# A change to a kernel

A Trainium2 kernel in raw Bass. Each change is traced through the code before it is run; then its result is given, and at the end why.

## The inputs

From the reference program:

~~~python
kernel_name = 'mk_conv_preact_d4_conv_nchw384_r2_411509'
~~~

The reference program's inputs, by name, type and shape:

~~~text
x: float32 [16, 192, 32, 32]
L0_conv_qkv_w: float32 [576, 192]
L0_conv_proj_w: float32 [192, 192]
L0_conv_proj_b: float32 [192]
L1_conv_x_proj_weight: float32 [4, 38, 192]
L1_conv_dt_projs_weight: float32 [4, 192, 6]
L1_conv_dt_projs_bias: float32 [4, 192]
L1_conv_A_logs: float32 [768, 16]
L1_conv_Ds: float32 [768]
L1_conv_ln_weight: float32 [192]
L1_conv_ln_bias: float32 [192]
L2_conv_weight: float32 [192, 1, 3, 3]
L2_conv_bias: float32 [192]
L3_conv_in_proj_w: float32 [844, 192]
L3_conv_conv_w: float32 [448, 1, 3, 3]
L3_conv_conv_b: float32 [448]
L3_conv_dt_bias: float32 [12]
L3_conv_A_log: float32 [12]
L3_conv_D: float32 [12]
L3_conv_norm_w: float32 [384]
L3_conv_norm_b: float32 [384]
L3_conv_out_proj_w: float32 [192, 384]
~~~

## The kernel

This version passes the check below. Parts that the changes do not touch are left out, as marked.

~~~python
from contextlib import ExitStack
import concourse.bass as bass
from concourse import mybir
F32 = mybir.dt.float32
BF16 = mybir.dt.bfloat16
ALU = mybir.AluOpType
ACT = mybir.ActivationFunctionType
AX = mybir.AxisListType
B, C, H, W = 16, 192, 32, 32
L = H * W
HALF = 512
CT = [128, C - 128]
HEADS, DH = 6, 32
K, N, R = 4, 16, 6
TOP = 30
NH, HP, NS = 12, 32, 32
DI = NH * HP
ZT = DI // 128
Q = 128
NCH = L // Q
RP = 2 * 2 * N
STACK = 2 * 32 + 2 * NH
XDW = 2 * (2 * N + R)
RING = 3
PAD = H + 2
SOFTPLUS_LINEAR = 30.0
REPLACED = -3.0e38
def consts():
    import numpy as np
    ch = np.arange(C)
    same = (ch[:, None] // 6 == ch[None, :] // 6).astype(np.float32) / 6
    group = np.zeros((128, 2, 256), np.float32)
# ... lines 33 to 39 stand in the diff
    sel_head = np.zeros((STACK, DI), np.float32)
    for part in range(3):
        for sign in range(2):
            rows = 32 * part + NH * sign + h
            stack[rows, h] = 1
            stack[rows, NH + sign] = 1
        sel_head[32 * part + h] = h[:, None] == np.arange(DI)[None, :] // HP
    i = np.arange(128)
    return {
        "ident": np.eye(128, dtype=np.float32),
        "group": group,
        "ones": np.ones((128, 128), np.float32),
        "sel_y_": sel_y,
        "upper": (i[:, None] <= i[None, :]).astype(np.float32),
        "head_blocks": stack,
        "sel_head": sel_head,
        "mask": np.where(i[:, None] <= i[None, :], 0, -1e30).astype(np.float32),
    }
def build(nc, x, out, wqk, wv, wp, pb, xpw, dtw, dtb, alog, ds, lnw, lnb, cw, cb, wz, wx, wdt,
          mcw, mcb, dtb3, alog3, d3, nw, nb, wo, ident, group, ones, sel_y_, upper, head_blocks,
          sel_head, mask, n_batch=B, phases=4):
    ctx = ExitStack()
    with ctx:
        def sb(name, shape, dt=F32):
            return ctx.enter_context(nc.sbuf_tensor(name, shape, dt))
        sems = []
        def sem(name):
            s = ctx.enter_context(nc.semaphore(name))
            sems.append(s)
            return s
        c_ident = sb("c_ident", [128, 128])
        c_identb = sb("c_identb", [128, 128], BF16)
# ... lines 72 to 78 stand in the diff
        c_mask = sb("c_mask", [128, 128], BF16)
        w_qk = sb("w_qk", [128, 2, 3 * 128])
        w_v = sb("w_v", [128, 2, C])
        w_p = sb("w_p", [128, 2, 256])
        v_pb = sb("v_pb", [128, 2])
        w_xp = sb("w_xp", [128, 2, 2, XDW])
        w_dt = sb("w_dt", [128, 2, 3, 128])
        v_dtb = sb("v_dtb", [128, 6])
        v_na = sb("v_na", [128, K * 24])
        v_ds = sb("v_ds", [128, 2, K])
        v_dsum = sb("v_dsum", [128, 2])
        v_lnw = sb("v_lnw", [128, 2])
        v_lnb = sb("v_lnb", [128, 2])
        v_cw = sb("v_cw", [128, 2, 9])
# ... lines 93 to 104 left out
        w_o = sb("w_o", [128, ZT, C])
# ... lines 106 to 116 left out
        def area(shape, dt=F32):
            n = 1
            for s in shape:
                n *= s
            words = n if dt == F32 else (n + 1) // 2
            v = arena[:, used[0]:used[0] + words]
            used[0] += words
            assert used[0] <= WORDS, used[0]
            if dt != F32:
                v = v.bitcast(dt)
            if len(shape) > 1:
                names = "abcd"[:len(shape)]
                v = v.rearrange(f"p ({' '.join(names)}) -> p {' '.join(names)}",
                                **{n_: s for n_, s in zip(names[1:], shape[1:])})
            return v
        ps = [ctx.enter_context(nc.psum_tensor(f"ps{i}", [128, L], F32)) for i in range(4)]
        dt_d = nc.dram_tensor("scan_dt", [n_batch, K, C, L], F32).ap()
        du_d = nc.dram_tensor("scan_dtu", [n_batch, K, C, L], F32).ap()
        bc_d = nc.dram_tensor("scan_bc", [n_batch, 2, 2 * 2 * N, L], F32).ap()
# ... lines 136 to 141 left out
        s_al = sem("decay_rates_loaded")
        s_at = sem("decay_rates_turned")
        s_na = sem("decay_rates_in_rows")
# ... lines 145 to 147 left out
        with nc.Block() as block:
            loads = []
            def two(dst, src):
                loads.append((dst[0:128, 0], src[0:128]))
                loads.append((dst[0:64, 1], src[128:192]))
            loads += [(c_ident[:], ident), (c_group[:], group), (c_ones[:], ones), (sel_y[:], sel_y_),
# ... lines 154 to 157 left out
            two(w_p[:, :, 0:C], wp)
            two(w_p[:, :, C:256], wp[:, 128:C])
            two(v_pb, pb)
            loads.append((v_pb[64:128, 1], pb[128:192]))
            for g in range(2):
                for i in range(2):
                    at = 2 * N * i
                    two(w_xp[:, :, g, at:at + N], xpw[:, 2 * g, 16 * i:16 * i + N])
                    two(w_xp[:, :, g, at + N:at + 2 * N], xpw[:, 2 * g + 1, 16 * i:16 * i + N])
                    at = 2 * 2 * N + R * i
                    two(w_xp[:, :, g, at:at + R], xpw[:, 2 * g + i, 96:96 + R])
                    loads.append((w_dt[at:at + R, g, i, :], dtw[:, g + 2 * i, 0:128]))
                    loads.append((w_dt[at:at + R, g, 2, 64 * i:64 * i + 64], dtw[:, g + 2 * i, 128:C]))
                    loads.append((v_dtb[:, 3 * g + i], dtb[g + 2 * i, 0:128]))
                    loads.append((v_dtb[64 * i:64 * i + 64, 3 * g + 2], dtb[g + 2 * i, 128:C]))
            for k in range(K):
                loads.append((v_ds[0:128, 0, k], ds[k, 0:128]))
                loads.append((v_ds[0:64, 1, k], ds[k, 128:C]))
# ... lines 176 to 180 left out
            two(w_x, wx)
            two(w_dt3, wdt)
            for t in range(4):
                n = min(128, DI + 2 * NS - 128 * t)
                loads.append((v_mcw[0:n, t], mcw[128 * t:128 * t + n]))
                loads.append((v_mcb[0:n, t], mcb[128 * t:128 * t + n]))
            loads.append((v_mcbC[:], mcb[DI + NS:DI + 2 * NS]))
            loads.append((v_dtb3[:], dtb3.partition_broadcast(128)))
            loads.append((v_na3[:], alog3.partition_broadcast(128)))
            for h in range(NH):
                loads.append((v_d3[HP * (h % 4):HP * (h % 4) + HP, h // 4:h // 4 + 1],
                              d3[h:h + 1].partition_broadcast(HP)))
            for t in range(ZT):
                loads.append((v_nw[:, t], nw[128 * t:128 * t + 128]))
# ... lines 195 to 202 stand in the diff
                        dst = dst.unsqueeze(len(dst.shape))
                    if len(src.shape) < len(dst.shape):
                        src = src.unsqueeze(len(src.shape))
                    queue.dma_start(dst, src).then_inc(done, 16)
# ... lines 207 to 218 stand in the diff
                load(pool, sw, s_ld2)
            @block.scalar
            def _(act):
                act.wait_ge(s_wz, 1)
# ... lines 223 to 237 stand in the diff
                nc.vector.tensor_copy(c_mask[:], mask_f[:, :]).then_inc(s_w, 1)
                nc.vector.tensor_copy(c_selhead[:], selhead_f[0:STACK, :]).then_inc(s_w, 1)
                nc.vector.tensor_scalar(c_mean[:], c_ones[:], 1.0 / C, None, ALU.mult).then_inc(s_w, 1)
                nc.vector.memset(v_eps5[:], 1e-5).then_inc(s_w, 1)
                nc.vector.memset(g_mv[:], 0.0).then_inc(s_w, 1)
                for tap in range(9):
                    nc.vector.tensor_scalar(diag[:, tap, :], c_ident[0:64, 0:64], v_mcw[0:64, 3, tap:tap + 1],
                                            None, ALU.mult).then_inc(s_w, 1)
                for c, m in enumerate(CT):
                    nc.vector.reduce_sum(v_dsum[0:m, c:c + 1], v_ds[0:m, c, :], AX.X).then_inc(s_ds, 1)
                dve.wait_ge(s_we, 2)
                nc.vector.tensor_scalar(v_na[:], v_na[:], -1.0, None, ALU.mult).then_inc(s_w, 1)
                nc.vector.tensor_scalar(v_na3[:], v_na3[:], -1.0, None, ALU.mult).then_inc(s_w, 1)
        g_stat = sem("group_stats_ready")
# ... lines 252 to 256 left out
        def norm_stats(h, x_in=X):
            for t, n in enumerate(CT):
                nc.vector.bn_stats(g_st[0:n, t, h, :], x_in[0:n, t, HALF * h:HALF * h + HALF]).then_inc(g_dve, 1)
        def norm_dve(dve, u, writes, x_in=X, begun=False, room=None, rows_of=CT):
# ... lines 261 to 263 left out
            for t, n in enumerate(CT):
# ... lines 265 to 267 left out
            nc.vector.tensor_tensor(g_mv[:, :, 2], g_mv[:, :, 0], g_mv[:, :, 0], ALU.mult).then_inc(g_stat, 1)
# ... lines 269 to 273 left out
            nc.vector.tensor_tensor(g_t[:, :, 3], g_t[:, :, 0], g_t[:, :, 0], ALU.mult).then_inc(g_dve, 1)
# ... lines 275 to 281 left out
            for m in range(2):
                for t, n in enumerate(rows_of):
# ... lines 284 to 286 left out
                    nc.vector.tensor_scalar(dst[:, rows, :], src[:, rows, :], g_t[0:n, t, 0:1], g_t[0:n, t, 2:3],
                                            ALU.subtract, ALU.mult).then_inc(g_xn, 1)
        def norm_pe(pe, u):
            pe.wait_ge(g_stat, u + 1)
            for t in range(2):
                for s, m in enumerate(CT):
# ... lines 293 to 345 left out
        def attn_sp(sp):
            where = {"QM": QM, "QL": QL, "KM": KM, "KL": KL, "HI": HI, "MI": MI, "LO": LO}
            for t in range(PAIRS):
                for part, ready in (("HI", a_qkc), ("MI", a_mi), ("LO", a_lo)):
                    for k in range(2):
                        for h in (2 * t, 2 * t + 1):
                            i, r = place(h, k)
                            sp.wait_ge(ready, i + 1)
                            for dst, at, src in PARTS[k]:
                                if src == part:
                                    sp.dma_start(where[dst][DH * at:DH * at + DH, h, :],
# ... lines 357 to 364 left out
        def attn_pe(pe):
            def project(i, P):
                for h in range(2):
                    pe.wait_ge(g_xn, 2 * (h + 1))
                    for c, m in enumerate(CT):
# ... lines 370 to 372 left out
            def values(j):
                if j % 4 == 0:
                    pe.wait_ge(a_rs, j // 4 + 1)
                for c, m in enumerate(CT):
                    mm = nc.tensor.matmul(ps[j // 4][:, 256 * (j % 4):256 * (j % 4) + C],
# ... lines 378 to 452 left out
            for c, kk in enumerate(CT):
                for m in range(2):
                    pe.wait_ge(a_o, 4 * (PAIRS - 1) + (2 * m + 2 if c == 1 else 0))
                    for o, n in enumerate((128, 128)):
# ... lines 457 to 460 left out
        def attn_act(act):
            def high(i):
                act.wait_ge(a_qk, i + 1)
                nc.scalar.activation(HI[:, i, :], ps[i][:], ACT.Copy).then_inc(a_qkc, 1)
            def middle(i):
                act.wait_ge(a_rs, i + 1)
                nc.scalar.activation(MI[:, i, :], RS[:, i, :], ACT.Copy).then_inc(a_mi, 1)
# ... lines 468 to 471 left out
            for g in range(2):
                act.wait_ge(a_v, g + 1)
                nc.scalar.activation(V[:, 4 * g:4 * g + 4, :, 0:DH],
                                     ps[g][:].rearrange("p (j c) -> p j c", j=4)[:, :, 0:C].rearrange(
                                         "p j (h d) -> p j h d", d=DH), ACT.Copy).then_inc(a_vc, 1)
            def guard(t):
                act.wait_ge(a_r, t + 1)
                for e in range(2):
                    nc.scalar.activation(QL[2 * DH:REST, 2 * t + e, :], ps[3][64 * e + 32:64 * e + 33, :], ACT.Copy,
                                         scale=-1.0).then_inc(a_rc, 1)
            guard(0)
            for t in range(PAIRS):
                for j in range(NCH):
                    if NCH * t + j >= 2:
                        act.wait_ge(a_pv, NCH * t + j - 1)
                    for e in range(2):
                        act.wait_ge(a_st, 2 * (NCH * t + j) + e + 1)
                        nc.scalar.activation(PT[:, 2 * (j % 2) + e, :], ps[e][:], ACT.Exp, scale=DH ** -0.5).then_inc(a_e, 1)
# ... lines 490 to 496 left out
                nc.scalar.activation(OC[:, :], ps[2][:], ACT.Copy).then_inc(a_oc, 1)
        def attn_dve(dve, b):
# ... lines 499 to 501 left out
            def maxima(t, both):
                for i in range(2 * NCH * t, 2 * NCH * (t + 1)):
# ... lines 504 to 508 left out
                    if t == 2:
# ... lines 510 to 514 left out
                        if k in (2, 4):
                            dve.wait_ge(a_rd, k)
                            scale(0, k // 2 - 1)
# ... lines 518 to 525 left out
            for m in range(2):
                for o, n in enumerate((128, 128)):
# ... lines 528 to 536 left out
        def scale(t, m):
            cols = slice(HALF * m, HALF * m + HALF)
            for e in range(2):
                h, r = 2 * t + e, 64 * e
                nc.vector.tensor_tensor(OA[DH * (h % 4):DH * (h % 4) + DH, h // 4, cols], OC[r:r + 32, cols],
                                        RD[r + 32:r + 64, cols], ALU.mult).then_inc(a_o, 1)
        def divide(dve, t):
            dve.wait_ge(a_oc, t + 1)
            for m in range(2):
                invert(slice(HALF * m, HALF * m + HALF))
                dve.wait_ge(a_rd, 4 + 2 * (t - 1) + m + 1)
                scale(t, m)
        used[0] = 0
        XT = area([2, L])
        XD = area([2, L])
        DT = area([6, L])
        DU = area([6, L])
        Bb = area([K, L])
        Cb = area([K, L])
        dtr = area([RING, L])
        dur = area([RING, L])
        bu = area([2, L])
        hs = area([2, L])
        YA = area([2, L])
        hc = [DT[:, 0, :], DT[:, 1, :], DT[:, 2, :], DU[:, 0, :], DU[:, 1, :], DU[:, 2, :]]
        RSTD = bu[:, 0, :]
        m_t = sem("scan_transposed_ready")
        m_xd = sem("scan_xdbl_psum_ready")
        m_xc = sem("scan_xdbl_copied")
        m_dtp = sem("scan_dt_psum_ready")
        m_cl = sem("scan_dt_clamped")
        m_e = sem("scan_dt_exp")
        m_ln = sem("scan_dt_log")
        m_dt = sem("scan_dt_ready")
        m_dup = sem("scan_dtu_ready_by_pool")
        m_dud = sem("scan_dtu_ready_by_vector")
        m_w = [sem(f"scan_rows_in_dram_{s}") for s in range(2)]
        m_bl = [sem(f"scan_b_block_loaded_{k}") for k in range(K)]
        m_cl_ = [sem(f"scan_c_block_loaded_{k}") for k in range(K)]
        m_dtl = [sem(f"scan_dt_block_loaded_{i}") for i in range(RING)]
        m_dul = [sem(f"scan_dtu_block_loaded_{i}") for i in range(RING)]
        m_bp = sem("scan_b_block_in_psum")
        m_da = sem("scan_decay")
        m_buv = sem("scan_input_by_vector")
        m_bup = sem("scan_input_by_pool")
        m_h = sem("scan_state")
        m_hc = sem("scan_product")
        m_y = sem("scan_products_summed")
        m_ev = sem("scan_group_taken")
        m_mu = sem("scan_mean_ready")
        m_ce = sem("scan_centred")
        m_sq = sem("scan_squares_ready")
        m_va = sem("scan_var_ready")
        m_sd = sem("scan_std_ready")
        m_rs = sem("scan_rstd_ready")
        m_n = sem("scan_normalised")
# ... lines 593 to 613 stand in the diff
            else:
                eng.wait_ge(m_buv, inputs_by_vector(i))
        DT_PS = (2, 3, 0, 1, 2, 3)
        def source(u):
            s, v = u // 3, u % 3
            return (XN, XT)[s][:, 0 if v < 2 else 1, :]
        def scan_pe(pe):
            for s in range(2):
                if s == 1:
                    pe.wait_ge(m_t, 2)
                for h in range(2):
                    if s == 0:
                        pe.wait_ge(g_xn, 4 + 2 * (h + 1))
                    for c, m in enumerate(CT):
# ... lines 628 to 631 left out
            for u in range(6):
                s, v = u // 3, u % 3
                pe.wait_ge(m_xc, (1, 1, 1, 2, 2, 2)[u])
                if u >= 4:
                    pe.wait_ge(m_dt, u - 3)
                for h in range(2):
                    mm = nc.tensor.matmul(ps[DT_PS[u]][:, HALF * h:HALF * h + HALF], w_dt[RP:XDW, s, v, :],
                                          XD[RP:XDW, s, HALF * h:HALF * h + HALF], start=True, stop=True)
                mm.then_inc(m_dtp, 1)
            pe.wait_ge(m_dt, 6)
            for n in range(NSTEP // BATCH):
                pe.wait_ge(m_hc, BATCH * (n + 1))
                g = STEPS[BATCH * n][0]
                if g > 0 and BATCH * n == GROUP_END[g - 1] + 1:
                    pe.wait_ge(m_ev, g)
                seen = {st[3] for st in STEPS[GROUP_END[g - 1] + 1 if g else 0:BATCH * n]}
# ... lines 648 to 654 stand in the diff
                        fresh.add(q)
                mm.then_inc(m_y, 1)
            for src, ready, each, done, P in ((YA, m_ev, 0, m_mu, ps[0]), (hs, m_sq, 2, m_va, ps[1])):
                for h in range(2):
                    pe.wait_ge(ready, 4 if src is YA else 2 + each * h)
                    for c, m in enumerate(CT):
                        mm = nc.tensor.matmul(P[:, HALF * h:HALF * h + HALF], c_mean[0:m, :],
# ... lines 662 to 667 stand in the diff
                for v in range(3):
                    u = 3 * s + v
                    sp.wait_ge(m_dt, u + 1)
                    if v < 2:
                        sp.dma_start(dt_d[b, s + 2 * v, 0:128, :], DT[:, u, :]).then_inc(m_w[s], 16)
                    else:
                        for i in range(2):
                            sp.dma_start(dt_d[b, s + 2 * i, 128:C, :], DT[64 * i:64 * i + 64, u, :]).then_inc(m_w[s], 16)
                    if u % 2 == 0:
                        sp.wait_ge(m_dup, u // 2 + 1)
                    else:
                        sp.wait_ge(m_dud, u // 2 + 1)
                    if v < 2:
                        sp.dma_start(du_d[b, s + 2 * v, 0:128, :], DU[:, u, :]).then_inc(m_w[s], 16)
# ... lines 682 to 706 stand in the diff
                nc.scalar.activation(XT[:, c, :].rearrange("p (w h) -> p w h", h=H),
                                     XN[:, c, :].rearrange("p (h w) -> p w h", w=W), ACT.Copy).then_inc(m_t, 1)
            for s in range(2):
                act.wait_ge(m_xd, s + 1)
                nc.scalar.activation(XD[0:XDW, s, :], ps[s][0:XDW, :], ACT.Copy).then_inc(m_xc, 1)
            for u in range(6):
                act.wait_ge(m_cl, u + 1)
                nc.scalar.activation(DT[:, u, :], DT[:, u, :], ACT.Exp).then_inc(m_e, 1)
                act.wait_ge(m_e, u + 1)
# ... lines 716 to 733 stand in the diff
                    act.wait_ge(m_ce, 2 * h + c + 1)
                    nc.scalar.activation(hs[0:m, c, halves[h]], YA[0:m, c, halves[h]], ACT.Square).then_inc(m_sq, 1)
            for h in range(2):
                act.wait_ge(m_va, h + 1)
                nc.scalar.activation(RSTD[:, halves[h]], ps[1][:, halves[h]], ACT.Ln, bias=v_eps5[:]).then_inc(m_sd, 1)
            for h in range(2):
                act.wait_ge(m_sd, h + 1)
                nc.scalar.activation(RSTD[:, halves[h]], RSTD[:, halves[h]], ACT.Exp, scale=-0.5).then_inc(m_rs, 1)
            for h in range(2):
                for c, m in enumerate(CT):
                    act.wait_ge(m_n, 2 * h + c + 1)
                    nc.scalar.activation(YA[0:m, c, halves[h]], YA[0:m, c, halves[h]], ACT.Gelu, bias=v_lnb[0:m, c:c + 1],
                                         scale=v_lnw[0:m, c:c + 1]).then_inc(m_ge, 1)
        def scan_dve(dve):
# ... lines 748 to 755 left out
            def times_u(u):
                dve.wait_ge(m_dt, u + 1)
                nc.vector.tensor_tensor(DU[:, u, :], DT[:, u, :], source(u), ALU.mult).then_inc(m_dud, 1)
# ... lines 759 to 769 left out
            softplus(4)
            softplus(5)
            times_u(5)
            def taken(g):
                last = GROUP_END[g] // BATCH + 1
                dve.wait_ge(m_y, last)
                c = g % 2
                n = CT[c]
                if g < 2:
                    nc.vector.scalar_tensor_tensor(YA[0:n, c, :], XN[0:n, c, :], v_dsum[0:n, c:c + 1], ps[3][0:n, :],
                                                   ALU.mult, ALU.add).then_inc(m_ev, 1)
                else:
                    dve.wait_ge(m_ev, g - 1)
                    y = YA[0:n, c, :].rearrange("p (h w) -> p h w", w=W)
# ... lines 784 to 796 stand in the diff
                    dve.wait_ge(m_hc, i - 1)
                o = slice(None, None, -1) if k >= 2 else slice(None)
                nc.vector.tensor_tensor_scan(hs[:, i % 2, o], ps[2][:, o], bu[:, i % 2, o], 0.0, ALU.mult,
                                             ALU.add).then_inc(m_h, 1)
                for g_ in range(3):
                    if i == GROUP_END[g_] + 3:
                        taken(g_)
            taken(3)
            halves = [slice(HALF * h, HALF * h + HALF) for h in range(2)]
            for h in range(2):
                dve.wait_ge(m_mu, h + 1)
                for c, m in enumerate(CT):
                    nc.vector.tensor_tensor(YA[0:m, c, halves[h]], YA[0:m, c, halves[h]], ps[0][0:m, halves[h]],
                                            ALU.subtract).then_inc(m_ce, 1)
            for h in range(2):
                dve.wait_ge(m_rs, h + 1)
                for c, m in enumerate(CT):
                    dve.wait_ge(m_sq, 2 * h + c + 1)
                    nc.vector.tensor_tensor(YA[0:m, c, halves[h]], YA[0:m, c, halves[h]], RSTD[0:m, halves[h]],
                                            ALU.mult).then_inc(m_n, 1)
            for h in range(2):
                for c, m in enumerate(CT):
                    dve.wait_ge(m_ge, 2 * h + c + 1)
                    nc.vector.tensor_tensor(X[0:m, c, halves[h]], X[0:m, c, halves[h]], YA[0:m, c, halves[h]],
                                            ALU.add).then_inc(m_x, 1)
                if h == 0:
                    dve.wait_ge(m_x, 2)
                    norm_stats(0)
        def scan_pool(pool):
            for u in (0, 2, 4):
                pool.wait_ge(m_dt, u + 1)
                if u >= 3:
# ... lines 829 to 849 stand in the diff
        S = [area([2, L]) for _ in range(2)]
        M8 = area([2, 5, 8])
        XPv = XP.rearrange("p t (h w) -> p t h w", w=PAD)
        k_z = sem("conv_border_cleared")
        k_cd = sem("conv_taps_ready")
        k_s = sem("conv_psum_ready")
        k_sc = sem("conv_scores_ready")
        k_m = sem("topk_steps")
        k_x = sem("conv_added")
        def conv_pe(pe):
            pe.wait_ge(g_xn, 12)
            pe.wait_ge(k_z, 1)
            pe.wait_ge(k_cd, 9)
            for h in range(2):
# ... lines 864 to 872 left out
        def conv_pool(pool):
            pool.wait_ge(m_y, NSTEP // BATCH)
            pool.wait_ge(m_ev, 4)
            pool.memset(XP[:, :, :], 0.0).then_inc(k_z, 1)
            for tap in range(9):
                pool.tensor_scalar(CD[:, tap, :], c_ident[:], v_cw[:, 0, tap:tap + 1], 1.0,
                                   ALU.mult, ALU.mult).then_inc(k_cd, 1)
        def conv_dve(dve):
# ... lines 881 to 888 left out
            step(nc.vector.tensor_scalar(acc, XPv[0:64, 1, 0:H, 0:W], v_cw[0:64, 1, 0:1], v_cb[0:64, 1:2],
                                         ALU.mult, ALU.add))
            for tap in range(1, 9):
                step(nc.vector.scalar_tensor_tensor(acc, XPv[0:64, 1, tap // 3:tap // 3 + H, tap % 3:tap % 3 + W],
                                                    v_cw[0:64, 1, tap:tap + 1], acc, ALU.mult, ALU.add))
            for t, n in ((1, CT[1]), (0, CT[0])):
# ... lines 895 to 903 left out
                step(nc.vector.scalar_tensor_tensor(
                    S[1][0:n, t, :].rearrange("p (h w) -> p h w", w=W), S[0][0:n, t, :].rearrange("p (h w) -> p h w", w=W),
                    REPLACED, XPv[0:n, t, 1:1 + H, 1:1 + W], ALU.is_equal, ALU.mult))
# ... lines 907 to 1000 left out
        def mix_pe(pe):
            def project(s):
# ... lines 1003 to 1007 left out
                for h in range(2):
                    pe.wait_ge(g_xn, 12 + 2 * (h + 1))
                    for c, m in enumerate(CT):
# ... lines 1011 to 1013 left out
            for s in range(5):
                project(s)
                if s == 2:
                    for j in range(NCH):
                        for c, m in enumerate(CT):
# ... lines 1019 to 1048 left out
            def exponents(c):
# ... lines 1050 to 1054 left out
                for g in range(3):
# ... lines 1056 to 1058 left out
                    mm = nc.tensor.matmul(P, c_identb[:], c_mask[:].unsqueeze(1).to_broadcast([128, 4, Q]),
# ... lines 1060 to 1069 left out
            def out_proj(h):
                if h == 0:
                    pe.wait_ge(b_exc, NCH)
                for t in range(ZT):
                    pe.wait_ge(b_gz, ZT * h + t + 1)
                    for o, n in enumerate(CT):
# ... lines 1076 to 1085 left out
            for c in range(NCH):
# ... lines 1087 to 1116 left out
                if c < NCH // 2:
                    if c >= 1:
                        pe.wait_ge(b_zhc, c)
                    for k, m in enumerate(CT):
# ... lines 1121 to 1132 left out
        def mix_act(act):
            act.wait_ge(b_z, 2)
            def projected(s):
# ... lines 1136 to 1138 left out
                if i < 4:
                    nc.scalar.activation(CPv[0:n, i, 1:1 + H, 1:1 + W], ps[p][0:n, :].rearrange(
                        "p (h w) -> p h w", w=W), ACT.Copy).then_inc(b_zc, 1)
                else:
                    nc.scalar.activation(Z[:, i - 4, :], ps[p][:], ACT.Copy).then_inc(b_zc, 1)
# ... lines 1144 to 1146 left out
            nc.scalar.activation(e_t[:, :], e_t[:, :], ACT.Exp).then_inc(b_d3, 1)
# ... lines 1148 to 1151 left out
            nc.scalar.activation(csp[0:STACK, :], ps[2][0:STACK, :], ACT.Copy).then_inc(b_hi, 1)
            act.wait_ge(b_res, 1)
            nc.scalar.activation(csp[32:64, :], csres[32:64, :], ACT.Copy).then_inc(b_mid, 1)
            nc.scalar.activation(csmid[64:STACK, :], csres[64:STACK, :], ACT.Copy).then_inc(b_mid, 1)
# ... lines 1156 to 1165 left out
            nc.scalar.activation(dte[:, :], dte[:, :], ACT.Exp).then_inc(b_dec, 1)
            nc.scalar.activation(dec[:, :], dec[:, :], ACT.Exp).then_inc(b_dec, 1)
            def decays(c):
# ... lines 1169 to 1171 left out
                nc.scalar.activation(EX[:, c % 2, 0:L], ps[0][:], ACT.Exp)
                nc.scalar.activation(EX[:, c % 2, L:L + HALF], ps[1][:, 0:HALF], ACT.Exp).then_inc(b_exc, 1)
# ... lines 1174 to 1178 left out
            def scale(h):
# ... lines 1180 to 1182 left out
                nc.scalar.activation(rs[:, :], ps[1][:, HALF:L], ACT.Ln, bias=v_eps5[:], scale=C / DI).then_inc(b_sd, 1)
                act.wait_ge(b_sd, 2 * h + 1)
                nc.scalar.activation(rs[:, :], rs[:, :], ACT.Exp, scale=-0.5).then_inc(b_sd, 1)
            decays(0)
            for c in range(NCH):
# ... lines 1188 to 1190 left out
                nc.scalar.activation(ECS[:, c % 2, :], ps[3][:, HALF:HALF + DI], ACT.Exp).then_inc(b_ec, 1)
                if c + 1 < NCH:
                    decays(c + 1)
                if 1 <= c <= NCH // 2:
                    act.wait_ge(b_zh, c)
                    nc.scalar.activation(Z[:, 1 + (c - 1) // 2, half((c - 1) % 2)], ps[1][:, HALF:L],
                                         ACT.Copy).then_inc(b_zhc, 1)
                if c == NCH // 2 + 1:
                    squares(0)
                if c == NCH // 2 + 2:
                    scale(0)
            squares(1)
            scale(1)
        def blocks(eng, c, done):
            eng.tensor_tensor(csb[0:STACK, c % 2, :].rearrange("p (h q) -> p h q", q=Q),
                              csi[0:STACK, tokens(c)].unsqueeze(1).to_broadcast([STACK, NH, Q]),
                              c_heads[:, 0:NH].unsqueeze(2).to_broadcast([STACK, NH, Q]), ALU.mult).then_inc(done, 1)
        def image_rows(t, lo, hi, tap):
            return CPv[:, t, lo + tap // 3:hi + tap // 3, tap % 3:tap % 3 + W]
        def convolve(t, taps, lo=0):
            dve = nc.vector
            acc = XC[:, t, :].rearrange("p (h w) -> p h w", w=W)[:, lo:H, :]
            for tap in taps:
                src, w = image_rows(t, lo, H, tap), v_mcw[:, t, tap:tap + 1]
                if tap == 0:
                    dve.tensor_scalar(acc, src, w, None, ALU.mult).then_inc(b_tap, 1)
                else:
                    dve.wait_ge(b_tap, 8 * t + tap)
                    dve.scalar_tensor_tensor(acc, src, w, acc, ALU.mult, ALU.add).then_inc(
                        b_xv if tap == 8 else b_tap, 1)
        def convolve_pool(pool):
            acc = XC[:, 2, :].rearrange("p (h w) -> p h w", w=W)[:, 0:POOL_ROWS, :]
            for tap in range(9):
# ... lines 1224 to 1226 left out
                pool.tensor_scalar(dst, image_rows(2, 0, POOL_ROWS, tap), v_mcw[:, 2, tap:tap + 1], 1.0,
                                   ALU.mult, ALU.mult).then_inc(b_xm, 1)
# ... lines 1229 to 1233 left out
        def mix_dve(dve):
            def heads(v):
                return v.unsqueeze(2).to_broadcast([v.shape[0], NH, HP])
# ... lines 1237 to 1239 left out
            bias = v_dtb3[:].unsqueeze(1).to_broadcast([128, NCH, NH])
# ... lines 1241 to 1250 left out
            na = v_na3[:].unsqueeze(1).to_broadcast([128, NCH, NH])
            da3 = dAT.rearrange("p (c h) -> p c h", h=NH)
            nc.vector.tensor_tensor(da3, dtT[:, :, :], na, ALU.mult).then_inc(b_da, 1)
            dve.wait_ge(b_da, 1)
            dve.wait_ge(b_z, 3)
            for sign in range(2):
                for p in range(3):
                    at = 32 * p + NH * sign
                    nc.vector.tensor_scalar(dAR[:, :, at:at + NH], da3, 1.0 - 2.0 * sign, None,
                                            ALU.mult).then_inc(b_da, 1)
# ... lines 1261 to 1272 left out
            for dst, own, ones_ in ((csi, NH, NH + 1), (csl, NH + 1, NH)):
                nc.vector.tensor_scalar(dst[0:STACK, :], csp[0:STACK, :], c_heads[:, own:own + 1],
                                        c_heads[:, ones_:ones_ + 1], ALU.mult, ALU.add).then_inc(b_st, 1)
# ... lines 1276 to 1279 left out
            def scaled_x(c):
# ... lines 1281 to 1284 left out
                nc.vector.tensor_tensor(XDT[:, c % 2, :].rearrange("p (h q) -> p h q", q=HP),
                                        ps[3][:, 0:DI].rearrange("p (h q) -> p h q", q=HP), heads(dtT[:, c, :]),
                                        ALU.mult).then_inc(b_xdt, 1)
            def attention(c):
# ... lines 1289 to 1291 left out
                nc.vector.tensor_tensor(att, att, ps[3][:, DI:DI + Q].unsqueeze(1).to_broadcast([128, NH, Q]),
                                        ALU.mult).then_inc(b_att, 1)
            def centre(h):
                y = Y[:, :, half(h)]
                dve.wait_ge(b_mu, h + 1)
                nc.vector.scalar_tensor_tensor(y, ps[1][:, HALF:L].unsqueeze(1).to_broadcast([128, ZT, HALF]),
                                               -C / DI, y, ALU.mult, ALU.add).then_inc(b_ce, 1)
            def finish(h):
                dve.wait_ge(b_sd, 2 * h + 2)
                dve.wait_ge(b_sq, h + 1)
                for t in range(ZT + 1):
                    if t < ZT:
                        y = Y[:, t, half(h)]
                        nc.vector.scalar_tensor_tensor(y, y, v_nw[:, t:t + 1], rs[:, :], ALU.mult,
                                                       ALU.mult).then_inc(b_n, 1)
                    if t >= 1:
                        y = Y[:, t - 1, half(h)]
                        dve.wait_ge(b_n, ZT * h + t)
                        nc.vector.scalar_tensor_tensor(y, y, v_nb[:, t - 1:t], Z[:, t - 1, half(h)], ALU.add,
                                                       ALU.mult).then_inc(b_gz, 1)
            def added(h):
                for o, n in enumerate(CT):
# ... lines 1314 to 1318 left out
            for c in range(NCH):
                if c >= 1:
                    dve.wait_ge(b_pr, c)
                nc.vector.tensor_tensor(st_t[0:32, :].rearrange("p (h q) -> p h q", q=HP),
                                        prev[0:32, c % 2, :].rearrange("p (h q) -> p h q", q=HP),
                                        heads(dec[0:32, NH * c:NH * c + NH]), ALU.mult).then_inc(b_pd, 1)
                dve.wait_ge(b_ec, c + 1)
                nc.vector.tensor_tensor(t1[:, :], ps[2][:, 0:DI], ECS[:, c % 2, :], ALU.mult).then_inc(b_y1, 1)
# ... lines 1327 to 1340 left out
                for t in range(ZT):
                    y = Y[:, t, tokens(c)]
                    ins = nc.vector.scalar_tensor_tensor(y, XC[:, t, tokens(c)], v_d3[:, t:t + 1], y, ALU.mult, ALU.add)
# ... lines 1344 to 1354 left out
        def mix_pool(pool):
# ... lines 1356 to 1363 left out
            for c in range(NCH):
# ... lines 1365 to 1371 left out
                pool.tensor_tensor(XW[:, c % 2, :].rearrange("p (h q) -> p h q", q=HP),
                                   XDT[:, c % 2, :].rearrange("p (h q) -> p h q", q=HP),
                                   dte[:, NH * c:NH * c + NH].unsqueeze(2).to_broadcast([128, NH, HP]),
                                   ALU.mult).then_inc(b_xw, 1)
        done, dones = [(a_x, 4), (m_x, 4), (k_x, 2), (b_x, 4)][phases - 1]
        with nc.Block() as block:
            @block.sync
            def _(sp):
                for c, m in enumerate(CT):
                    sp.dma_start(XI[0:m, c, :], x[0, 128 * c:128 * c + m, :]).then_inc(s_x, 16)
                sp.dma_start(XI[64:128, 1, :], x[0, 128:C, :]).then_inc(s_x, 16)
                sp.sem_inc(s_out, 1)
        with nc.Fori(0, n_batch) as b:
            with nc.Block() as block:
                @block.sync
                def _(sp):
                    attn_sp(sp)
                    sp.wait_ge(a_x, 4)
                    for c, m in enumerate(CT):
                        sp.dma_start(XI[0:m, c, :], x[b + 1, 128 * c:128 * c + m, :]).then_inc(s_x, 16)
                    sp.dma_start(XI[64:128, 1, :], x[b + 1, 128:C, :]).then_inc(s_x, 16)
# ... lines 1393 to 1395 left out
                    for c, m in enumerate(CT):
                        sp.dma_start(out[b, 128 * c:128 * c + m, :], X[0:m, c, :]).then_inc(s_out, 16)
                @block.tensor
                def _(pe):
# ... lines 1400 to 1412 left out
                def _(act):
# ... lines 1414 to 1425 left out
                def _(dve):
# ... lines 1427 to 1442 left out
                def _(pool):
# ... lines 1444 to 1451 left out
            for i, s in enumerate(sems):
                engines[i % len(engines)].sem_clear(s)
            nc.all_engine_barrier()
        with nc.Block() as block:
            @block.sync
            def _(sp):
                sp.wait_ge(s_x, 48 * (n_batch + 1))
                sp.wait_ge(s_out, 32 * n_batch + 1)
def layout(inp):
    import numpy as np
    f = {k: np.ascontiguousarray(v) for k, v in inp.items()}
    wqkv = f["L0_conv_qkv_w"].T
    def stacks(xp):
        o = np.zeros((C, K, 102), xp.dtype)
        for s in range(K):
            g, j = s // 2, s % 2
            for part in range(3):
                for i in range(2):
                    at = 32 * part + 16 * i
                    o[:, s, at:at + N] = xp[:, g + 2 * i, R + N * j:R + N * j + N]
# ... lines 1472 to 1475 left out
    d = {
        "x": np.concatenate([f["x"], f["x"][:1]]).reshape(B + 1, C, L),
        "wqk": np.concatenate([wqkv[:, :128], wqkv[:, C:C + 128], wqkv[:, 128:C], wqkv[:, C + 128:2 * C]], 1), "wv": wqkv[:, 2 * C:],
# ... lines 1479 to 1481 left out
        "dtb": f["L1_conv_dt_projs_bias"], "alog": f["L1_conv_A_logs"].reshape(K, C, N),
        "ds": f["L1_conv_Ds"].reshape(K, C), "lnw": f["L1_conv_ln_weight"], "lnb": f["L1_conv_ln_bias"],
        "cw": f["L2_conv_weight"].reshape(C, 9), "cb": f["L2_conv_bias"],
# ... lines 1485 to 1489 left out
    return {k: np.ascontiguousarray(v) for k, v in d.items()}
def kernel(**inputs):
    import numpy as np
# ... lines 1493 to 1499 left out
    args["out"] = nc.dram_tensor("out_x", (B, C, L), F32, kind="ExternalOutput").ap()
    build(nc, **args)
    r = run_bass_kernel_spmd(nc, [arrays], core_ids=[0])
    return r.results[0]["out_x"].reshape(B, C, H, W)
~~~

## The check

Each version is built for the chip and then run in the instruction-level simulator with its race detector on. The run must end, and the outputs must be finite and agree with the reference within bounds. A version can fail by a data race, a semaphore race, a deadlock, NaN or inf, wrong values, a read of memory that it has not written, or a refusal by the build. The simulator fills memory that was never written with NaN and refuses most reads of bytes that still belong to an earlier tile.

## Change 1, to the kernel above

~~~diff
--- before.py
+++ after.py
@@ -33,7 +33,7 @@
     group[:, 0, :C] = same[:128]
     group[:64, 1, :C] = same[128:]
     group[:, :, C:] = group[:, :, 128:C]
-    sel_y = (np.arange(128)[:, None, None] % 8 + 8 * np.arange(4)[None, :, None]
+    sel_y = (np.arange(128)[:, None, None] // 8 + 16 * np.arange(2)[None, :, None]
              == np.arange(32)[None, None, :]).astype(np.float32)
     h = np.arange(NH)
     stack = np.zeros((STACK, NH + 2), np.float32)
@@ -72,7 +72,7 @@
         c_group = sb("c_group", [128, 2, 256])
         c_ones = sb("c_ones", [128, 128])
         c_mean = sb("c_mean", [128, 128])
-        sel_y = sb("sel_y", [128, 4, 32])
+        sel_y = sb("sel_y", [128, 2, 32])
         c_upper = sb("c_upper", [128, 128])
         c_heads = sb("c_heads", [STACK, NH + 2])
         c_selhead = sb("c_selhead", [STACK, DI], BF16)
@@ -195,8 +195,8 @@
                 loads.append((v_nb[:, t], nb[128 * t:128 * t + 128]))
                 loads.append((w_o[:, t], wo[128 * t:128 * t + 128]))
             hw, hw2, sw = loads[0::3], loads[1::3], loads[2::3]
-            alog_f = area([K, C // 8, N])
-            alog_t = area([N, K * C // 8])
+            alog_f = area([K, C // 16, N])
+            alog_t = area([8, 2 * K * C // 16])
             def load(queue, part, done):
                 for dst, src in part:
                     if len(dst.shape) < len(src.shape):
@@ -207,12 +207,12 @@
             @block.sync
             def _(sp):
                 for k in range(K):
-                    sp.dma_start(alog_f[0:8, k], alog[k].rearrange("(j d) n -> d j n", d=8)).then_inc(s_al, 16)
+                    sp.dma_start(alog_f[0:16, k], alog[k].rearrange("(j d) n -> d j n", d=16)).then_inc(s_al, 16)
                 sp.wait_ge(s_wz, 1)
                 load(sp, hw, s_ld)
-                sp.wait_ge(s_at, 1)
-                for n in range(N):
-                    sp.dma_start(v_na[8 * n:8 * n + 8, :], alog_t[0:8, n, :]).then_inc(s_na, 16)
+                sp.wait_ge(s_at, 2)
+                for d in range(16):
+                    sp.dma_start(v_na[8 * d:8 * d + 8, :], alog_t[d:d + 1, :, :]).then_inc(s_na, 16)
             @block.gpsimd
             def _(pool):
                 pool.wait_ge(s_wz, 1)
@@ -223,15 +223,17 @@
                 load(act, hw2, s_ld)
                 act.wait_ge(s_ld, 16 * (len(hw) + len(hw2)))
                 act.wait_ge(s_ld2, 16 * len(sw))
-                act.wait_ge(s_na, 16 * N)
+                act.wait_ge(s_na, 16 * 16)
                 nc.scalar.activation(v_na[:], v_na[:], ACT.Exp).then_inc(s_we, 1)
                 nc.scalar.activation(v_na3[:], v_na3[:], ACT.Exp).then_inc(s_we, 1)
             @block.vector
             def _(dve):
                 nc.vector.memset(w_dt[RP:XDW, :, :, :], 0.0).then_inc(s_wz, 1)
                 dve.wait_ge(s_al, 16 * K)
-                nc.vector.tensor_copy(alog_t[0:8].rearrange("d n m -> d m n"),
-                                      alog_f[0:8].rearrange("d k j n -> d (k j) n")).then_inc(s_at, 1)
+                for f in range(2):
+                    nc.vector.tensor_copy(alog_t[0:16].rearrange("d n (m f) -> d m f n", f=2)[:, :, f, :],
+                                          alog_f[0:16].rearrange("d k j (f n) -> d (k j) f n", f=2)[:, :, f, :]).then_inc(
+                                              s_at, 1)
                 dve.wait_ge(s_ld, 16 * (len(hw) + len(hw2)))
                 dve.wait_ge(s_ld2, 16 * len(sw))
                 nc.vector.tensor_copy(c_identb[:], c_ident[:]).then_inc(s_w, 1)
@@ -593,21 +595,29 @@
         m_ge = sem("scan_gelu_ready")
         m_x = sem("scan_added")
         STEPS = []
+        RUNS = []
         for g, (s, c) in enumerate(((0, 0), (0, 1), (1, 0), (1, 1))):
-            for r in range(4):
-                for k in (s, s + 2):
+            for k in (s, s + 2):
+                RUNS.append((len(STEPS), k))
+                for r in range(2):
                     for q in range(4 if c == 0 else 2):
-                        STEPS.append((g, k, 16 * c + 4 * q + r, q, r))
+                        for f in range(2):
+                            STEPS.append((g, k, 8 * c + 2 * q + r, q, r, f))
         NSTEP = len(STEPS)
         GROUP_END = [max(i for i, st in enumerate(STEPS) if st[0] == g) for g in range(4)]
         BATCH = 4
         NHC = len(hc)
         def on_pool(i):
-            return i % 3 == 2
+            return i % 3 == 0
         def inputs_by_pool(i):
             return sum(on_pool(j) for j in range(i + 1))
         def inputs_by_vector(i):
             return i + 1 - inputs_by_pool(i)
+        def wait_inputs(eng, i):
+            if inputs_by_pool(i):
+                eng.wait_ge(m_bup, inputs_by_pool(i))
+            if inputs_by_vector(i):
+                eng.wait_ge(m_buv, inputs_by_vector(i))
         def wait_input(eng, i):
             if on_pool(i):
                 eng.wait_ge(m_bup, inputs_by_pool(i))
@@ -648,7 +658,7 @@
                 for h in range(2):
                     fresh = set(seen)
                     for i in range(BATCH * n, BATCH * n + BATCH):
-                        _, _, _, q, r = STEPS[i]
+                        _, _, _, q, r, _ = STEPS[i]
                         mm = nc.tensor.matmul(ps[3][32 * q:32 * q + 32, HALF * h:HALF * h + HALF], sel_y[:, r, :],
                                               hc[i % NHC][:, HALF * h:HALF * h + HALF], start=q not in fresh,
                                               stop=not any(st[0] == g and st[3] == q for st in STEPS[i + 1:]))
@@ -662,6 +672,21 @@
                                               src[0:m, c, HALF * h:HALF * h + HALF], start=(c == 0), stop=(c == 1))
                     mm.then_inc(done, 1)
         def scan_sp(sp, b):
+            def blocks_of(s, k):
+                if s == 1:
+                    last = RUNS[2 + k // 2 + 1][0] - 1
+                    wait_inputs(sp, last)
+                    sp.wait_ge(m_bp, 2 * (3 + k // 2))
+                for f in range(2):
+                    at = 2 * N * (k // 2) + 8 * f
+                    sp.dma_start(Bb[:, 2 * (k // 2) + f, :], bc_d[b, s, at:at + 8, :].unsqueeze(0).to_broadcast(
+                        [16, 8, L])).then_inc(m_bl[k], 16)
+                if s == 1:
+                    sp.wait_ge(m_hc, last + 1)
+                for f in range(2):
+                    at = 2 * N * (k // 2) + N + 8 * f
+                    sp.dma_start(Cb[:, 2 * (k // 2) + f, :], bc_d[b, s, at:at + 8, :].unsqueeze(0).to_broadcast(
+                        [16, 8, L])).then_inc(m_cl_[k], 16)
             for s in range(2):
                 sp.wait_ge(m_xc, s + 1)
                 sp.dma_start(bc_d[b, s, :, :], XD[0:RP, s, :]).then_inc(m_w[s], 16)
@@ -682,25 +707,28 @@
                     else:
                         for i in range(2):
                             sp.dma_start(du_d[b, s + 2 * i, 128:C, :], DU[64 * i:64 * i + 64, u, :]).then_inc(m_w[s], 16)
-            for i in range(NSTEP):
-                g, k, j, _, _ = STEPS[i]
-                s = g // 2
-                if i in (0, GROUP_END[1] + 1):
-                    sp.wait_ge(m_w[s], 9 * 16)
-                    for d in (s, s + 2):
-                        at = 2 * N * (d // 2)
-                        sp.dma_start(Bb[:, d, :], bc_d[b, s, at:at + N, :].unsqueeze(1).to_broadcast(
-                            [N, 8, L])).then_inc(m_bl[d], 16)
-                        sp.dma_start(Cb[:, d, :], bc_d[b, s, at + N:at + 2 * N, :].unsqueeze(1).to_broadcast(
-                            [N, 8, L])).then_inc(m_cl_[d], 16)
-                if i >= RING:
-                    sp.wait_ge(m_da, i - RING + 1)
-                sp.dma_start(dtr[:, i % RING, :], dt_d[b, k, 8 * j:8 * j + 8, :].unsqueeze(0).to_broadcast(
-                    [N, 8, L])).then_inc(m_dtl[i % RING], 16)
-                if i >= RING:
-                    wait_input(sp, i - RING)
-                sp.dma_start(dur[:, i % RING, :], du_d[b, k, 8 * j:8 * j + 8, :].unsqueeze(0).to_broadcast(
-                    [N, 8, L])).then_inc(m_dul[i % RING], 16)
+            for i in range(0, NSTEP, 2):
+                g, k, j, _, _, _ = STEPS[i]
+                s, m = g // 2, i // 2
+                if i == 0:
+                    blocks_of(s, s)
+                    blocks_of(s, s + 2)
+                if i == GROUP_END[1] + 1 - 16:
+                    sp.wait_ge(m_w[1], 9 * 16)
+                if i == GROUP_END[1] + 1 - 8 + 2:
+                    blocks_of(1, 1)
+                if i == GROUP_END[1] + 1 + 2:
+                    blocks_of(1, 3)
+                if i == 0:
+                    sp.wait_ge(m_w[0], 9 * 16)
+                if m >= RING:
+                    sp.wait_ge(m_da, i - 2 * RING + 2)
+                sp.dma_start(dtr[:, m % RING, :], dt_d[b, k, 16 * j:16 * j + 16, :].unsqueeze(1).to_broadcast(
+                    [16, 8, L])).then_inc(m_dtl[m % RING], 16)
+                if m >= RING:
+                    wait_inputs(sp, i - 2 * RING + 1)
+                sp.dma_start(dur[:, m % RING, :], du_d[b, k, 16 * j:16 * j + 16, :].unsqueeze(1).to_broadcast(
+                    [16, 8, L])).then_inc(m_dul[m % RING], 16)
         def scan_act(act):
             for c in range(2):
                 act.wait_ge(g_xn, 7 + c)
@@ -716,18 +744,19 @@
                 nc.scalar.activation(DT[:, u, :], DT[:, u, :], ACT.Ln, bias=1.0).then_inc(m_ln, 1)
             act.wait_ge(m_dt, 6)
             for i in range(NSTEP):
-                g, k, j, _, _ = STEPS[i]
-                if i in (0, GROUP_END[1] + 1):
-                    if i:
-                        act.wait_ge(m_buv, inputs_by_vector(i - 1))
-                    for e, d in enumerate((g // 2, g // 2 + 2)):
-                        act.wait_ge(m_bl[d], 16)
-                        nc.scalar.activation(ps[e][:], Bb[:, d, :], ACT.Copy).then_inc(m_bp, 1)
-                act.wait_ge(m_dtl[i % RING], 16 * (i // RING + 1))
+                g, k, j, _, _, f = STEPS[i]
+                if i in [r[0] for r in RUNS]:
+                    act.wait_ge(m_bl[k], 32)
+                    for e in range(2):
+                        if i:
+                            wait_inputs(act, i - 2 + e)
+                        nc.scalar.activation(ps[e][:], Bb[:, 2 * (k // 2) + e, :], ACT.Copy).then_inc(m_bp, 1)
+                act.wait_ge(m_dtl[i // 2 % RING], 16 * (i // 2 // RING + 1))
                 if i:
                     act.wait_ge(m_h, i)
-                nc.scalar.activation(ps[2][:], dtr[:, i % RING, :], ACT.Exp,
-                                     scale=v_na[:, 24 * k + j:24 * k + j + 1]).then_inc(m_da, 1)
+                at = 24 * k + 2 * j + f
+                nc.scalar.activation(ps[2][:], dtr[:, i // 2 % RING, :], ACT.Exp,
+                                     scale=v_na[:, at:at + 1]).then_inc(m_da, 1)
             halves = [slice(HALF * h, HALF * h + HALF) for h in range(2)]
             for h in range(2):
                 for c, m in enumerate(CT):
@@ -784,13 +813,13 @@
                     nc.vector.tensor_tensor(y, y, ps[3][0:n, :].rearrange("p (w h) -> p h w", h=H),
                                             ALU.add).then_inc(m_ev, 1)
             for i in range(NSTEP):
-                g, k, j, _, _ = STEPS[i]
+                g, k, j, _, _, f = STEPS[i]
                 if i >= 2:
                     dve.wait_ge(m_h, i - 1)
                 if not on_pool(i):
-                    dve.wait_ge(m_dul[i % RING], 16 * (i // RING + 1))
-                    dve.wait_ge(m_bp, 2 * (g // 2) + k // 2 + 1)
-                    nc.vector.tensor_tensor(bu[:, i % 2, :], dur[:, i % RING, :], ps[k // 2][:], ALU.mult).then_inc(m_buv, 1)
+                    dve.wait_ge(m_dul[i // 2 % RING], 16 * (i // 2 // RING + 1))
+                    dve.wait_ge(m_bp, 2 * (2 * g + k // 2) + f + 1)
+                    nc.vector.tensor_tensor(bu[:, i % 2, :], dur[:, i // 2 % RING, :], ps[f][:], ALU.mult).then_inc(m_buv, 1)
                 wait_input(dve, i)
                 dve.wait_ge(m_da, i + 1)
                 if i >= 2:
@@ -829,21 +858,23 @@
                     pool.wait_ge(m_t, 2)
                 pool.tensor_tensor(DU[:, u, :], DT[:, u, :], source(u), ALU.mult).then_inc(m_dup, 1)
             def state_input(i):
-                _, k, _, _, _ = STEPS[i]
-                pool.wait_ge(m_dul[i % RING], 16 * (i // RING + 1))
-                pool.wait_ge(m_bl[k], 16)
+                _, k, _, _, _, f = STEPS[i]
+                pool.wait_ge(m_dul[i // 2 % RING], 16 * (i // 2 // RING + 1))
+                pool.wait_ge(m_bl[k], 32)
                 if i >= 2:
                     pool.wait_ge(m_h, i - 1)
-                pool.tensor_tensor(bu[:, i % 2, :], dur[:, i % RING, :], Bb[:, k, :], ALU.mult).then_inc(m_bup, 1)
+                pool.tensor_tensor(bu[:, i % 2, :], dur[:, i // 2 % RING, :], Bb[:, 2 * (k // 2) + f, :], ALU.mult).then_inc(m_bup, 1)
             for i in range(NSTEP):
-                _, k, _, _, _ = STEPS[i]
+                _, k, _, _, _, f = STEPS[i]
+                if i == 0:
+                    state_input(0)
                 if i + 1 < NSTEP and on_pool(i + 1):
                     state_input(i + 1)
-                pool.wait_ge(m_cl_[k], 16)
+                pool.wait_ge(m_cl_[k], 32)
                 pool.wait_ge(m_h, i + 1)
                 if i >= NHC:
                     pool.wait_ge(m_y, (i - NHC) // BATCH + 1)
-                pool.tensor_tensor(hc[i % NHC], hs[:, i % 2, :], Cb[:, k, :], ALU.mult).then_inc(m_hc, 1)
+                pool.tensor_tensor(hc[i % NHC], hs[:, i % 2, :], Cb[:, 2 * (k // 2) + f, :], ALU.mult).then_inc(m_hc, 1)
         used[0] = 0
         XP = area([2, PAD * PAD])
         CD = area([9, 128])
~~~

### Trace

1. Hunks in order.
- consts: `sel_y` becomes [128,2,32], one at p//8 + 16r.
- build: `sb("sel_y", [128, 2, 32])`.
- areas: `alog_f` [K,12,16], `alog_t` [8,96].
- setup sync: loads of 16 partitions; waits `s_at` 2; 16 DMAs into `v_na`.
- setup scalar: waits `s_na` 256. Setup vector: two copies by f, each incrementing `s_at`.
- STEPS becomes a six-tuple with f; RUNS and `wait_inputs` are new; `on_pool` is i%3==0.
- scan_pe: unpacking only.
- scan_sp: new `blocks_of` (Bb, Cb, `bc_d`, `m_bl`, `m_cl_`), and the step loop goes in pairs with dtr/dur slot m%3.
- scan_act: ps[0]/ps[1] are refilled per run, with a new v_na column.
- scan_dve and scan_pool: slots i//2%3, ps[f], Bb/Cb index 2*(k//2)+f, waits of 32.

2. Layout of the decay rates. `alog_t[0:16]` is [16,8,96]; split "(m f)" gives m=48, and the f slice is [16,48,8] after the reorder. The source "(f n)" of 16 gives f=2, n=8, and (k j)=4*12=48, so its slice is also [16,48,8]. Each area is 768 words against 1536 before. Row d goes to partitions 8d..8d+7, 8*96 elements on both sides. Column 2(12k+j)+f = 24k+2j+f is exactly `at = 24 * k + 2 * j + f`. There are 16 DMAs, and `16 * 16` waits for all of them. `s_at` 2 counts both copies. The numbers agree.

3. Does the new packing sum to the right channels? Partition 8d+n holds channel d of block j and state 8f+n. `dt_d[b, k, 16 * j:16 * j + 16, :].unsqueeze(1)` repeats each row 8 times; the B rows with `unsqueeze(0)` repeat the 8-row group 16 times. With j=8c+2q+r, channel 16j+d is 128c+32q+16r+d, and the selector sends partition p to output row p//8+16r of quadrant q. Both f values add into that row. For c=1, q is 0 or 1, which is 64 channels. Values are consistent.

4. Counts. Group sizes are 32,16,32,16, so NSTEP=96 and GROUP_END is 31,47,79,95. RUNS start at 0,16,32,40,48,64,80,88 with k 0,2,0,2,1,3,1,3. All group ends fall on batch ends of 4. Within a batch the `fresh` set still tracks q, and `seen` uses st[3], still q. `start` is raised once per quadrant and bank half.

5. Ring reuse. At i=6, m=3, slot 0: `sp.wait_ge(m_da, i - 2 * RING + 2)` is 2, so steps 0 and 1 have finished reading dtr slot 0. `wait_inputs(sp, 1)` asks pool 1 and vector 1, both inputs. At i=50 it asks m_da 46 and inputs through 45, the last step of slot (25-3)%3. At i=94 it asks m_da 90. The load counter for slot m%3 is 16*(m//3+1), matching `i // 2 // RING + 1`. A later DMA on the same slot semaphore is issued only after the consumer passed the earlier value, so those waits are unambiguous.

6. PSUM refills. At i=16, act waits inputs 14 for ps[0] and 15 for ps[1], the last readers with f=0 and f=1. The vector side waits 2*(2g+k//2)+f+1; for i=64, g=2,k=3 gives run 5, value 11 or 12, matching the run order. At i=0, `act.wait_ge(m_dt, 6)` stands in front.

7. Pool's new schedule. At i=0 `state_input(0)` runs once, and step 1 is vector work. `state_input(3)` comes in trip 2, waiting m_h 2, before product 2. Product 1 precedes it, so no circle arises. Vector waits m_hc i-1 before reusing hs; at i=3 that is product 1, already past.

8. Refill of Bb/Cb for s=1. At i=42, `wait_ge(m_w[1], 144)` was done at i=32. `blocks_of(1, 1)` has last=39, waits inputs through 39, m_bp 6 (runs 0,1,2), and m_hc 40 before Cb. Steps through 41 are already loaded, so these can be reached. At i=50, last=47, m_bp 8, m_hc 48, with steps 48 and 49 loaded. k=3 first appears at 64. Pool's `state_input(48)` in trip 47 needs m_bl[1]=32, issued before slot m=21. No deadlock.

9. Now the first fill for s=0. Who orders the read of `bc_d[b,0]`? It is written by `sp.dma_start(bc_d[b, s, :, :], XD[0:RP, s, :]).then_inc(m_w[s], 16)`. The old text waited `sp.wait_ge(m_w[s], 9 * 16)` before both block loads. The new text at i=0 runs `blocks_of(s, s)` and `blocks_of(s, s + 2)` with s=0. The branch `if s == 1` is skipped, so nothing is waited on inside, and eight DMAs read bc_d rows 0..63 at once. Only afterwards comes `if i == 0: sp.wait_ge(m_w[0], 9 * 16)`.

10. Could an earlier wait cover it? Between the bc_d store and the loop, SP waits for m_xc, m_dt, m_dup and m_dud. Those are increments of scalar, vector and pool work. None of them waits on m_w, which is fed only by DMA completions. The printed lines of the first scan_sp loop show no m_w wait. Both transfers sit on the SP queue, but the Trainium skill's page "DMA: Bandwidth & Descriptors" says a DMA that reads what an earlier one wrote may see stale data even on the same engine and queue, and that the completion semaphore must be waited on by the issuer. The store into bc_d[b,0] and the loads into Bb and Cb are thus unordered. The suspicion holds.

11. Consequences in time: the store was issued many microseconds before, so its data has probably landed and values would probably look right. A detector built on ordering still finds the pair. dt_d and du_d reads come after the 144 wait (1+4+4=9 DMAs), so they are covered.

12. Weighing. Layout, counts, ring reuse, PSUM refills and waits for s=1 close. The remaining fault is the DRAM read-after-write on bc_d for s=0, present on every schedule since no semaphore joins the two sides. The forecast is a data race on `scan_bc`, at the first block loads of batch 0.

Verdict before the run: it fails with a data race (chance of passing: 8 in 100).

### Result

The version failed with a data race.

~~~text
RaceCondition: Single-core race (core 0)
READ(scan_bc) without proper synchronization with prior op WRITE(scan_bc) that updates scan_rows_in_dram_0 to 16, but this READ only waited on scan_rows_in_dram_0 >= 0. Both are SDMA packets (numbered per (queue, engine) ring, over the whole run, in the order their producers registered them): prior is packets on HWDGE queue of SP (qSPDynamicHW) engines 0,1,2,3,4,5,6,7,8,9,10,11,12,13,14,15 (#136 on engine 0); current is packets on HWDGE queue of SP (qSPDynamicHW) engines 0,1,2,3,4,5,6,7,8,9,10,11,12,13,14,15 (#154 on engine 0): the two DMAs spray these bytes over their engines differently (or  [cut]
Prior Instruction I-407 :  SP DMACopy out=[dt.float32@scan_bc_set:R[SP_tmp_405][[1024, 64], [1, 1024]], R64[SP_bcreg1_lo:SP_bcreg1_hi]] in=[dt.float32@arena_set+2048:[[36864, 64], [1, 1024]], R64[SP_bcreg1_lo:SP_bcreg1_hi]] queue=qSPDynamicHW mode=Copy oob_is_err=True cce_op=AluOpType.bypass single_packet=False ant_dge_precooked=False  update:S[scan_rows_in_dram_0]+=16
Current Instruction I-474 :  SP DMACopy out=[dt.float32@arena_set+16384:[[36864, 128], [1, 1], [1, 1024]], R64[SP_bcreg0_lo:SP_bcreg0_hi]] in=[dt.float32@scan_bc_set:R[SP_tmp_405][[0, 16], [1024, 8], [1, 1024]], R64[SP_bcreg0_lo:SP_bcreg0_hi]] queue=qSPDynamicHW mode=Copy oob_is_err=True cce_op=AluOpType.bypass single_packet=False ant_dge_precooked=False  update:S[scan_b_block_loaded_0]+=16
~~~

## Trying a fix

Step 9 already found this fault. The prior write is I-407, the `bc_d` store raising `scan_rows_in_dram_0` to 16; the current read is I-474, a `Bb` load raising `scan_b_block_loaded_0`, issued with only `>= 0` waited. The 144 wait must precede both `blocks_of` calls, covering all eight loads.

~~~diff
--- before.py
+++ after.py
@@ -712,4 +712,5 @@
                 s, m = g // 2, i // 2
                 if i == 0:
+                    sp.wait_ge(m_w[0], 9 * 16)
                     blocks_of(s, s)
                     blocks_of(s, s + 2)
@@ -720,6 +721,4 @@
                 if i == GROUP_END[1] + 1 + 2:
                     blocks_of(1, 3)
-                if i == 0:
-                    sp.wait_ge(m_w[0], 9 * 16)
                 if m >= RING:
                     sp.wait_ge(m_da, i - 2 * RING + 2)
~~~

All nine stores for s=0 are issued before the step loop, so the moved wait for 144 can be met and orders the `bc_d` store before every first block load, as well as the `dt_d` and `du_d` loads. For s=1 the wait at i=32 already precedes the refills at 42 and 50. No count or space changes. The remaining risk is a second fault in the ring reuse, the refills or left-out lines, hidden because the run stopped early. Chance of passing: 88 in 100.

The patched version passed the check.

The pass confirms that the read of `scan_bc` was the only fault the check met; the patched version was not run on a chip. The patch cures it: all eight first block loads now follow the full count of `m_w[0]`. Because that semaphore also counts the `dt_d` and `du_d` stores, these loads give up being in flight while those stores finish. The `RUNS` scheme and the rest of the change stay, and no other printed place needs mending.

## Why change 1 failed

The deciding rule is the one step 10 takes from the Trainium skill's page "DMA: Bandwidth & Descriptors": a shared queue or engine does not order a read after an earlier DMA's write, so the issuer waits for the store's full count. In the kernel before the change, `sp.wait_ge(m_w[s], 9 * 16)` stood ahead of the block loads. A chip may read stale bytes without it; how often was not run, and the dt and du work between store and load makes it likely rare.

The trace in hindsight. The forecast was right. Steps 9 and 10 decided it, and they hold. Step 11's "many microseconds before" is a guess about time that no run measured. Step 6 is wrong in one detail: input 15 is Pool's, since `on_pool(15)` holds, and `state_input` reads `Bb`, not PSUM. The last reader of `ps[1]` before the refill at i=16 is the vector step 13, which `wait_inputs(act, 15)` also covers, so the refill is still ordered. The patched version keeps the `RUNS` scheme, slot arithmetic and `v_na` layout, so its pass supports what steps 2 to 8 closed, as far as the simulator's check reaches.

To carry over. When a change moves DMAs that read a DRAM buffer ahead of a completion wait, check for each moved read that it is still issued after a wait on the storing DMA's full count, made by the issuer or by an engine whose later signal the issuer waits for; a shared queue is not an order.
